# A change to a kernel

A Trainium2 kernel in raw Bass. Each change is traced through the code before it is run; then its result is given, and at the end why.

## The inputs

From the reference program:

~~~python
kernel_name = 'mk_recurrent_d1_jaxref_r4_57ef6a'
~~~

The reference program's inputs, by name, type and shape:

~~~text
L0_attn_x: float32 [4, 1024, 256]
L0_attn_Wq: float32 [256, 1024]
L0_attn_bq: float32 [1024]
L0_attn_Wkv: float32 [256, 256]
L0_attn_bkv: float32 [256]
L0_attn_Wo: float32 [1024, 256]
L0_ffn_router_w: float32 [256, 8]
L0_ffn_router_b: float32 [8]
L0_ffn_w1: float32 [8, 256, 1024]
L0_ffn_b1: float32 [8, 1024]
L0_ffn_w2: float32 [8, 1024, 256]
L0_ffn_b2: float32 [8, 256]
~~~

## The kernel

This version passes the check below. Parts that the changes do not touch are left out, as marked.

~~~python
from contextlib import ExitStack
import numpy as np
import concourse.bass as bass
from concourse import mybir
F32, F16, BF16, I32, U32 = (mybir.dt.float32, mybir.dt.float16, mybir.dt.bfloat16, mybir.dt.int32,
                            mybir.dt.uint32)
ALU, ACT, AX = mybir.AluOpType, mybir.ActivationFunctionType, mybir.AxisListType
ds = bass.ds
P = 128
WS = 64.0
EPS = 1e-5
MASKED = -3.0e38
FAR = -3.0e38
HEADS, HD = 8, 128
BLK = 256
PASSES = ((0, 0), (0, 1), (1, 0))
# ... lines 17 to 41 left out
        self.nc, self.at = nc, -(-at // 64) * 64
# ... lines 43 to 50 left out
def build(nc, x, wq, bq, wkv, bkv, wo, rw, rb, w1, b1, w2, b2, cst, pe, out):
    NB_, T, D = x.shape
    N = NB_ * T
    NT = N // P
    E, _, H = w1.shape
    DC, HT = D // P, H // P
    QT = T // P
    MOST = N // BLK
    TWIN = N // P - 1
    UNITS = 2 * N // P + E - 1
    NBLK = UNITS - TWIN
    C_TH, C_BL = C_E + E, C_E + E + 2 * MOST
    C_FU = C_BL + UNITS
    C_LN, C_TK = C_FU + NBLK, C_FU + NBLK + P
# ... lines 65 to 70 left out
    WE = 2 * W1 + 2 * W2
    B_Q, B_K = E * HT, E * HT + HEADS
    PIECES = 8
# ... lines 74 to 76 left out
    of = out.rearrange("b t d -> (b t) d").rearrange("(n p) d -> p n d", p=P)
    xp_d = nc.dram_tensor("xn_split", (N, 2 * D), F16, kind="Internal").ap()
    xp_v = xp_d.rearrange("(n p) d -> p n d", p=P)
    rows_d = nc.dram_tensor("expert_rows", (SLOTS, 2 * D), F16, kind="Internal").ap()
    y_d = nc.dram_tensor("expert_outputs", (SLOTS, D), F32, kind="Internal").ap()
    y_v = y_d.rearrange("(k p) d -> p k d", p=P)
    xT_d = nc.dram_tensor("xn_turned", (NB_ - 1, P, QT * 2 * DC * P), F16, kind="Internal").ap()
    wo_d = nc.dram_tensor("wo_split", (P, 2, HEADS, D), F16, kind="Internal").ap()
    def tensors(ctx):
        def pb(name, shape, dt):
            return ctx.enter_context(nc.psum_tensor(name, shape, dt))
        def sem(name):
            return ctx.enter_context(nc.semaphore(name))
        return pb, sem
# ... lines 91 to 94 left out
    blk_e = kept.take("blk_e", [P, NBLK], I32)
    bias = kept.take("bias", [P, E * HT + HEADS + 2], F32)
    id16 = kept.take("id16", [P, P], F16)
# ... lines 98 to 100 left out
    wkv_p = kept.take("wkv_p", [P, 2, DC, 2 * HD], F16)
# ... lines 102 to 104 left out
    rowx = [moe.take(f"rowx{i}", [P, 2 * D], F16) for i in range(4)]
    bxT = [moe.take(f"bxT{i}", [P, 2, 2 * DC, P], F16) for i in range(3)]
    table_at = moe.at - 2 * 2 * 2 * DC * P * 2
    w_at = moe.at
    w_p = moe.take("w_p", [P, E * WE], F16)
    y = [moe.take(f"y{i}", [P, 2, D], F32) for i in range(3)]
    wo_b = moe.take("wo_b", [P, 2, 2, D], F16)
# ... lines 112 to 119 left out
    half = Arena(nc, x_at + NT * D * 2)
    w_raw.append(half.take("a_w_raw1", [P, PIECES, 512], F32))
    assert half.at <= raw_end
    xTb_next = top.take("xTb_next", [P, QT, 2 * DC, P], F16)
    wq_late = top.take("wq_late", [P, 2 * DC * HEADS * HD], F16)
    whole = ExitStack()
    wl = [whole.enter_context(nc.semaphore(f"w_loaded{i}")) for i in range(2)]
    ws_, wh_, wd_ = (whole.enter_context(nc.semaphore(s)) for s in ("w_scaled", "w_high", "w_done"))
# ... lines 128 to 133 left out
    y_o = [whole.enter_context(nc.semaphore(f"y_stored{i}")) for i in range(3)]
    xk_ = whole.enter_context(nc.semaphore("xT_kept"))
    wk_ = whole.enter_context(nc.semaphore("wo_kept"))
    ld = [whole.enter_context(nc.semaphore(f"rows_in{i}")) for i in range(3)]
    eu_ = whole.enter_context(nc.semaphore("e_up"))
    AHEAD = 8
# ... lines 140 to 151 left out
    PLAIN = TWIN - (NBLK - TWIN)
    ORDER = list(range(PLAIN)) + [b for j in range(NBLK - TWIN) for b in (PLAIN + j, TWIN + j)]
# ... lines 154 to 156 left out
    FLOW = [m for n in range(NBLK) for m in units_of(n)]
    def places_of(n):
        at = sum(len(units_of(k)) for k in range(n))
        return range(at, at + len(units_of(n)))
    def loaded(n):
        return sum(16 * len(units_of(k)) for k in range(2, n + 1) if k % 3 == n % 3)
    def load(eng, n):
        if n >= 3:
            eng.wait_ge(eu_, 4 * (n - 3) + 4)
        for t, m in enumerate(places_of(n)):
# ... lines 167 to 186 left out
    def halves(p):
# ... lines 188 to 199 left out
        at = e * WE + 2 * W1 + (part - 4) * 4 * D
        both = w_p[:, at:at + 4 * D].rearrange("p (g b d) -> p b g d", b=2, d=D)
        return both[:, 0], both[:, 1], D
    def split(eng, p):
# ... lines 204 to 210 left out
        eng.tensor_scalar(full, full, WS, 1.0, ALU.mult, ALU.mult).then_inc(ws_, 1)
# ... lines 212 to 218 left out
    def first_low(eng, q):
        hi, lo, _ = halves(q)
        eng.wait_ge(wh0_, q + 1)
        eng.scalar_tensor_tensor(lo, raw_of(q), WS, hi, ALU.mult, ALU.subtract).then_inc(wd_, 1)
    def put_wo(eng, i):
        eng.dma_start(wo_d[:, :, 2 * i:2 * i + 2, :], wo_b[:, :, :, :]).then_inc(wk_, 16)
    with whole:
        front(nc, locals())
        attention(nc, locals())
GROUPS = ((7,), (6, 0), (5, 1), (4, 2), (3,))
BUF = (0, 1, 0, 1, 2)
BACK = (3, 3, 2, 2, 5)
PAIRS = (3, 0, 2, 1)
# ... lines 232 to 239 stand in the diff
        for k in range(5 * heads):
            n, i = k // 5, k % 5
            b = n // HEADS
            job, bank = None, "J"
            if n == 0:
                job, bank = (("V", 0, 0), ("V", 0, 1), ("Q", 2, 0), ("Q", 2, 1), None)[i], ("J", "O0", "O1", "J", "")[i]
            elif i in (0, 2) and n + 2 < heads:
# ... lines 247 to 253 left out
    def issued(self, k):
        return sum(1 for s in self.at if s < k)
    def turned(self, q):
        return sum(1 for p in range(q + 1) if self.order[p][0] != "V")
# ... lines 258 to 261 left out
def routing(v, ctx, sem, psU):
    T, QT, D, DC, E, NT, NBLK, UNITS, MOST, TWIN = (v[k] for k in ("T", "QT", "D", "DC", "E", "NT", "NBLK", "UNITS", "MOST", "TWIN"))
    SC, HT, PIECES, CW, C_TH, C_BL, C_FU, C_LN, C_TK, C_TRI, TRI = (v[k] for k in ("SC", "HT", "PIECES", "CW", "C_TH", "C_BL", "C_FU", "C_LN", "C_TK", "C_TRI", "TRI"))
    pos, who, gate, blk_e, bias, id16, idb, maskb, pe_sb = (v[k] for k in (
        "pos", "who", "gate", "blk_e", "bias", "id16", "idb", "maskb", "pe_sb"))
# ... lines 267 to 275 left out
    def sb(name, shape, dt):
        return area.take("a_" + name, shape, dt)
    c_sb = sb("tables", [P, CW], F32)
    x_all = v["x_all"]
    xp = sb("xp", [P, NT, 2, D], F16)
    xT = sb("xT", [P, NT - QT, 2 * DC, P], F16)
    dead = Arena(v["nc"], v["x_at"])
    oh_r = dead.take("a_oh_r", [P, CHUNKS, P, PER], F16)
    assert dead.at <= v["x_at"] + NT * D * 2
    oh_q = sb("oh_q", [P, CHUNKS, UNITS, PER], F16)
    L, L2, slot = (sb(s, [P, NT, E], F32) for s in ("L", "L2", "slot"))
    both, oh = (sb(s, [P, 2, NT, E], F32) for s in ("both", "oh"))
    cand, oh0, oh1 = both[:, 0], oh[:, 0], oh[:, 1]
    tri16 = sb("tri16", [P, PARTS, TRI], F16)
    tot16 = sb("tot16", [P, PARTS * P], F16)
    over = Arena(v["nc"], v["table_at"])
    lane16 = over.take("a_lane16", [P, P, PER], F16)
    unit16 = over.take("a_unit16", [P, UNITS, PER], F16)
    assert over.at <= v["w_at"]
    ids16 = sb("ids16", [P, NT], F16)
    r16 = sb("r16", [P, COLS], F16)
    q16 = sb("q16", [P, COLS], F16)
    up16 = sb("up16", [P, P], F16)
    one16 = sb("one16", [P, P], F16)
# ... lines 300 to 303 left out
    rw_p = sb("rw_p", [P, 2, DC, E], F16)
# ... lines 305 to 307 left out
    M16 = sb("M16", [P, NT * E], F16)
    m_ = [sb(f"m{i}", [P, NT], F32) for i in range(2)]
    at_ = sb("at", [P, 2, NT], F32)
# ... lines 311 to 315 left out
    cmpb = sb("cmpb", [P, max(NBLK, 2 * MOST) * E], F32)
    bf = sb("bf", [P, 2, NBLK], F32)
# ... lines 318 to 325 left out
    s_x = [sem(f"x_loaded{i}") for i in range(LOADS)]
    s_w = [sem(f"w_in{i}") for i in range(4)]
    (s_c, s_ct, s_br, s_pe, s_z, s_one, s_bn, s_var, s_sd, s_rs, s_xn, s_xh, s_ld, s_t, s_ea, s_ed, s_cc, s_tab) = map(sem, (
        "tables_in", "prefix_table_in", "biases_in", "positions_in", "zeroed", "ones", "stats", "variance", "std", "rstd",
        "xn", "xn_hi", "xn_lo", "turned", "out_by_act", "out_by_dve", "casts", "tables_cast"))
    (s_b, s_bz, s_rh, s_rl, s_lg, s_ch, s_pos, s_diff, s_pick, s_tot, s_t16, s_cnt, s_e, s_oh, s_sp) = map(sem, (
        "bias_turned", "bias_kept", "rw_hi", "rw_lo", "logits", "chain", "slots_known",
        "top_diff", "picked", "totals", "totals_kept", "counted", "exp_diff", "one_hot", "slots_placed"))
    def before(p, some):
        return sum(1 for i in range(p + 1) if i in some)
    def turned(p):
        return xTb_next[:, 2 * p:2 * p + 2] if p < QT // 2 else xT[:, 2 * p - QT:2 * p - QT + 2]
# ... lines 338 to 344 left out
    def on_tensor(eng):
        def turn(p):
# ... lines 347 to 349 left out
            bank = turn_bank[p % 4].bitcast(F16)
            for t in range(2):
                for h in range(2):
                    for c in range(DC):
                        at = (4 * t + 2 * h + c) * P
                        mm = eng.transpose(bank[:, at:at + P], xp[:, 2 * p + t, h, c * P:(c + 1) * P], id16[:, :])
            mm.then_inc(s_t, 1)
        def logits(p):
# ... lines 358 to 360 left out
            for i in range(2):
                t, k = 2 * p + i, 0
                for a, b in PASSES:
                    for c in range(DC):
                        mm = eng.matmul(psL[:, t * E:(t + 1) * E], turned(p)[:, i, 2 * a + c, :], rw_p[:, b, c, :],
                                        start=(k == 0), stop=(k == 3 * DC - 1))
                        k += 1
            if p == TWOS - 1:
                mm.then_inc(s_lg, 1)
        def counts():
            eng.wait_ge(s_one, 1)
            eng.wait_ge(s_pick, 1)
            for h in range(PARTS):
                mm = eng.matmul(psJ[:, h * P:(h + 1) * P], M16[:, h * P:(h + 1) * P], one16[:, :], start=True, stop=True)
            mm.then_inc(s_tot, 1)
# ... lines 376 to 380 left out
        def place(s):
            eng.wait_ge(s_oh, s + 1)
            for j in range(PER):
                mm = eng.matmul(psJ[:, 0:UNITS], oh_r[:, s, :, j], oh_q[:, s, :, j],
                                start=(s == 0 and j == 0), stop=(s == CHUNKS - 1 and j == PER - 1))
            if s == CHUNKS - 1:
                mm.then_inc(s_sp, 1)
# ... lines 388 to 401 left out
    def on_scalar(eng):
        def high(p):
            eng.wait_ge(s_xn, p + 1)
            sl = slice(2 * p, 2 * p + 2)
            eng.activation(xp[:, sl, 0, :], x_all[:, sl, :], ACT.Copy).then_inc(s_xh, 1)
        def out(p):
            eng.wait_ge(s_t, p + 1)
            eng.activation(turned(p).rearrange("p t h n -> p (t h n)"), turn_bank[p % 4].bitcast(F16), ACT.Copy).then_inc(s_ea, 1)
# ... lines 410 to 413 left out
        for dst, src in ((rw_s[:, :, :], rw.rearrange("(c p) e -> p c e", p=P)),
# ... lines 415 to 418 left out
            eng.dma_start(dst, src).then_inc(s_br, 16)
# ... lines 420 to 423 left out
        for dst, src in ((id16[:, :], c_sb[:, 0:P]), (idb[:, :], c_sb[:, 0:P]), (maskb[:, :], c_sb[:, P:2 * P]),
                         (up16[:, :], c_sb[:, 2 * P:3 * P])):
            eng.activation(dst, src, ACT.Copy).then_inc(s_cc, 1)
        eng.wait_ge(s_br, 80)
        eng.activation(rw_p[:, 0], rw_s[:, :, :], ACT.Copy, scale=WS).then_inc(s_rh, 1)
        for k in range(2):
            sl = slice(k * HALF, (k + 1) * HALF)
            for p in range(k * TWOS // 2, (k + 1) * TWOS // 2):
                if p == k * TWOS // 2:
                    eng.wait_ge(s_var, k + 1)
                    eng.activation(rs[:, 0, sl], mv[:, sl, 1], ACT.Sqrt, bias=eps[:, :]).then_inc(s_sd, 1)
                high(p)
                if p >= 2 and p - 2 not in OUT_DVE:
                    out(p - 2)
                if p == 7:
                    eng.wait_ge(s_b, 1)
                    eng.activation(bias[:, 0:E * HT], psJ[:, 0:E * HT], ACT.Copy).then_inc(s_bz, 1)
                    eng.activation(bias[:, E * HT:ROWS - 1], psJ[:, E * HT:ROWS - 1], ACT.Copy, scale=SC).then_inc(s_bz, 1)
                    eng.activation(bias[:, ROWS - 1:], psJ[:, ROWS - 1:ROWS], ACT.Copy).then_inc(s_bz, 1)
# ... lines 443 to 446 left out
        for dst, src in ((tri16[:, :, :], c_sb[:, C_TRI:].rearrange("p (h t) -> p h t", t=TRI)),
                         (lane16[:, :, :], lanes.unsqueeze(2).to_broadcast([P, P, PER])),
                         (unit16[:, :, :], units.unsqueeze(2).to_broadcast([P, UNITS, PER])), (ids16[:, :], ids)):
            eng.activation(dst, src, ACT.Copy).then_inc(s_tab, 1)
# ... lines 451 to 458 left out
    def on_vector(eng):
# ... lines 460 to 470 left out
        def variance(n1, sl):
# ... lines 472 to 475 left out
            step(eng.tensor_scalar(mv[:, sl, 0], mv[:, sl, 0], 0.5, None, ALU.mult))
            link(eng.tensor_tensor(rs[:, 1, sl], rs[:, 1, sl], rs[:, 1, sl], ALU.mult))
            link(eng.tensor_scalar(rs[:, 1, sl], rs[:, 1, sl], 0.25, None, ALU.mult))
            eng.scalar_tensor_tensor(mv[:, sl, 1], rs[:, 2, sl], 1.0 / D, rs[:, 1, sl], ALU.mult, ALU.add).then_inc(s_var, 1)
        def rstd(k, sl):
# ... lines 481 to 483 left out
            link(eng.tensor_tensor(rs[:, 3, sl], rs[:, 2, sl], rs[:, 2, sl], ALU.mult))
            link(eng.tensor_tensor(rs[:, 3, sl], rs[:, 3, sl], rs[:, 1, sl], ALU.mult))
            link(eng.tensor_scalar(rs[:, 3, sl], rs[:, 3, sl], -0.5, 1.5, ALU.mult, ALU.add))
            eng.tensor_tensor(rs[:, 0, sl], rs[:, 2, sl], rs[:, 3, sl], ALU.mult).then_inc(s_rs, 1)
            eng.wait_ge(s_rs, k)
        def normal(p):
            for t in (2 * p, 2 * p + 1):
                a = eng.tensor_scalar(x_all[:, t, :], x_all[:, t, :], mv[:, t, 0:1], rs[:, 0, t:t + 1], ALU.subtract, ALU.mult)
# ... lines 492 to 496 left out
        def out(p):
            eng.wait_ge(s_t, p + 1)
            eng.tensor_copy(turned(p).rearrange("p t h n -> p (t h n)"), turn_bank[p % 4].bitcast(F16)).then_inc(s_ed, 1)
# ... lines 500 to 508 left out
        def choose(i):
            src, hot = ((L, oh0), (L2, oh1))[i]
            if i == 0:
                eng.wait_ge(s_lg, 1)
                link(eng.scalar_tensor_tensor(L[:, :, :], psL.rearrange("p (n e) -> p n e", e=E), 1.0 / WS,
                                              rbb[:, :].unsqueeze(1).to_broadcast([P, NT, E]), ALU.mult, ALU.add))
            link(eng.tensor_reduce(m_[i][:, :], src[:, :, :], AX.X, ALU.max))
            link(eng.tensor_tensor(cand[:, :, :], src[:, :, :], wide_e(m_[i][:, :]), ALU.is_lt))
            link(eng.scalar_tensor_tensor(cand[:, :, :], cand[:, :, :], float(E), numbers, ALU.mult, ALU.add))
            link(eng.tensor_reduce(ix[i][:, :], cand[:, :, :], AX.X, ALU.min))
            link(eng.tensor_tensor(hot[:, :, :], numbers, wide_e(ix[i][:, :]), ALU.is_equal))
            if i == 0:
                link(eng.scalar_tensor_tensor(L2[:, :, :], oh0[:, :, :], FAR, L[:, :, :], ALU.mult, ALU.add))
# ... lines 522 to 525 left out
        def gates():
# ... lines 527 to 529 left out
            step(eng.tensor_tensor(gate[:, 1, :], ex[:, 0, :], gate[:, 0, :], ALU.mult))
        def blocks():
# ... lines 532 to 542 left out
            step(eng.tensor_scalar(first[:, :], se[1][:, 1, E - 1:E], 2.0, 2.0 * TWIN, ALU.mult, ALU.max))
            step(eng.tensor_scalar(ends[:, :], se[1][:, 1, :], 2.0, None, ALU.mult))
            step(eng.tensor_scalar(lim[:, :], nbl[:, 1, :], float(BLK), None, ALU.mult))
            link(eng.tensor_tensor(se[0][:, :, :], se[1][:, :, :], nbl[:, :, :], ALU.subtract))
            link(eng.scalar_tensor_tensor(move[:, :], se[0][:, 0, :], first[:, :], ends[:, :], ALU.add, ALU.subtract))
        def ranks():
# ... lines 549 to 551 left out
            step(eng.scalar_tensor_tensor(slot[:, :, :], row(se[0][:, 1, :]), float(BLK), rank, ALU.mult, ALU.add))
            link(eng.tensor_tensor(cand[:, :, :], rank, row(lim[:, :]), ALU.is_ge))
            link(eng.tensor_tensor(cand[:, :, :], cand[:, :, :], row(move[:, :]), ALU.mult))
            link(eng.scalar_tensor_tensor(slot[:, :, :], cand[:, :, :], float(P), slot[:, :, :], ALU.mult, ALU.add))
        def slots():
            link(eng.tensor_tensor(both[:, :, :, :], oh[:, :, :, :], slot[:, :, :].unsqueeze(1).to_broadcast([P, 2, NT, E]), ALU.mult))
            link(eng.tensor_reduce(at_[:, :, :], both[:, :, :, :], AX.X, ALU.add))
# ... lines 559 to 561 left out
            eng.scalar_tensor_tensor(r16[:, :], q16[:, :], -float(P), at_[:, :, :].rearrange("p i n -> p (i n)"),
                                     ALU.mult, ALU.add).then_inc(s_pos, 1)
            eng.wait_ge(s_pos, 1)
        def owners():
            cb = cmpb[:, 0:NBLK * E].rearrange("p (k e) -> p k e", e=E)
            ones = NBLK - TWIN
            step(eng.tensor_scalar(last[:, :], se[1][:, 0, :], first[:, :], None, ALU.add))
            link(eng.tensor_tensor(cb, c_sb[:, C_FU:C_FU + NBLK].unsqueeze(2).to_broadcast([P, NBLK, E]),
                                   ends[:, :].unsqueeze(1).to_broadcast([P, NBLK, E]), ALU.is_ge))
            link(eng.tensor_reduce(bf[:, 0, :], cb, AX.X, ALU.add))
            link(eng.tensor_tensor(cb[:, 0:ones], c_sb[:, C_FU + TWIN:C_FU + NBLK].unsqueeze(2).to_broadcast([P, ones, E]),
                                   last[:, :].unsqueeze(1).to_broadcast([P, ones, E]), ALU.is_ge))
            step(eng.tensor_reduce(bf[:, 1, TWIN:], cb[:, 0:ones], AX.X, ALU.add))
            link(eng.scalar_tensor_tensor(bf[:, 0, :], bf[:, 0, :], float(E), bf[:, 0, :], ALU.is_lt, ALU.mult))
            link(eng.tensor_tensor(bf[:, 0, TWIN:], bf[:, 0, TWIN:], bf[:, 1, TWIN:], ALU.add))
            eng.tensor_scalar(blk_e[:, :], bf[:, 0, :], float(E - 1), None, ALU.min).then_inc(v["own_"], 1)
        def one_hots(s):
# ... lines 579 to 583 left out
            eng.tensor_tensor(oh_q[:, s], oh_q[:, s], ids16[:, c:c + PER].unsqueeze(1).to_broadcast([P, UNITS, PER]),
                              ALU.mult).then_inc(s_oh, 1)
# ... lines 586 to 593 left out
        for g in (5, 6, 7):
            stats(g)
            if g == 5:
                eng.wait_ge(s_rh, 1)
                eng.scalar_tensor_tensor(rw_p[:, 1], rw_s[:, :, :], WS, rw_p[:, 0], ALU.mult, ALU.subtract).then_inc(s_rl, 1)
# ... lines 599 to 632 left out
    def on_sync(eng):
# ... lines 634 to 639 left out
        for g in range(4):
            low_done(eng, 4 * g + 3)
            eng.dma_start(xp_v[:, g * QT:(g + 1) * QT, :], xp[:, g * QT:(g + 1) * QT].rearrange("p n h d -> p n (h d)")).then_inc(xs_, 16)
# ... lines 643 to 647 left out
        for b in range(3):
# ... lines 649 to 651 left out
            eng.dma_start(xT_d[b], xT[:, b * QT:(b + 1) * QT].rearrange("p t h n -> p (t h n)")).then_inc(v["xk_"], 16)
# ... lines 653 to 655 left out
def experts(v, ctx, sem, psU, psY):
    D, DC, E, HT, H, W1, W2, WE, NBLK, UNITS = (v[k] for k in ("D", "DC", "E", "HT", "H", "W1", "W2", "WE", "NBLK", "UNITS"))
    blk_e, bias, w_p, bxT, b2, y_v, ld, up_ = (v[k] for k in ("blk_e", "bias", "w_p", "bxT", "b2", "y_v", "ld", "eu_"))
# ... lines 659 to 661 left out
    wd_, PIECES, AHEAD, QT, y_o, y = (v[k] for k in ("wd_", "PIECES", "AHEAD", "QT", "y_o", "y"))
    R, U, PAIR = 2 * P, 6, HT // 2
    area = Arena(v["nc"], v["moe_at"])
    sb = area.take
    b2b = sb("b2b", [P, E * D], F32)
    h32 = [sb(f"h32_{i}", [P, 2, R], F32) for i in range(4)]
    hp = [sb(f"hp{i}", [P, 2, HT, R], F16) for i in range(2)]
    assert area.at <= v["top_at"]
    b_l = sem("b2_in")
    (rl_, hh_, hl_, dn_, yb_) = map(sem, ("e_relu", "e_hi", "e_lo", "e_down", "e_rows"))
# ... lines 672 to 692 left out
    def on_tensor(eng):
# ... lines 694 to 696 left out
        def up(n, g, k):
            w, tiles = PAIR * n + g // 2, len(units_of(n))
            a, b = PASSES[k // DC]
            c = k % DC
            mm = eng.matmul(psU[w % U][:, g % 2, 0:tiles * P].rearrange("p (t r) -> p t r", t=tiles),
                            weight(n, a * W1 + c * H + g * P, P), bxT[n % 3][:, 0:tiles, 2 * b + c, :],
                            start=(k == 0), stop=(k == 3 * DC - 1))
            if g % 2 and k == 3 * DC - 1:
                mm.then_inc(up_, 1)
        def down(n, t, g, k):
            a, b = PASSES[k]
            mm = eng.matmul(psY[n % 2][:, t, :], hp[n % 2][:, a, g, t * P:(t + 1) * P],
                            weight(n, 2 * W1 + (2 * g + b) * D, D),
                            start=(g == 0 and k == 0), stop=(g == HT - 1 and k == 2))
            if t == len(units_of(n)) - 1 and g == HT - 1 and k == 2:
                mm.then_inc(dn_, 1)
        def rooms(n, g):
            if n < NBLK and g % 2 == 0 and PAIR * n + g // 2 >= U:
# ... lines 715 to 719 left out
        for n in range(NBLK + 1):
            if n < NBLK:
# ... lines 722 to 731 left out
            even = n < NBLK and twin and len(units_of(n)) == 2
            for g in range(HT):
# ... lines 734 to 741 left out
                for k in range(3 * DC):
                    if 0 < n < NBLK and not even:
# ... lines 744 to 748 left out
                known = min(NBLK, n + 2 + max(0, n - 8))
                if g in (2, PAIR) and len(es) < known - (g == 2):
                    es.append(expert(eng, len(es)))
    def on_scalar(eng):
        def store(n):
            eng.wait_ge(yb_, n + 1)
            m, tiles = units_of(n)[0], len(units_of(n))
            eng.dma_start(y_v[:, m:m + tiles, :], y[n % 3][:, 0:tiles, :]).then_inc(y_o[n % 3], 16)
        eng.wait_ge(v["own_"], 1)
        for n in range(NBLK):
            e = expert(eng, n)
            rows = len(units_of(n)) * P
            for q in range(PAIR):
# ... lines 762 to 765 left out
                for g in range(2):
                    a = eng.activation(h32[w % 4][:, g, 0:rows], psU[w % U][:, g, 0:rows], ACT.Relu,
                                       bias=bias[:, ds(e * HT + 2 * q + g, 1)], scale=1.0 / WS)
# ... lines 769 to 771 left out
            if n + 3 < NBLK:
# ... lines 773 to 775 left out
        for n in range(NBLK - 2, NBLK):
            store(n)
    def on_vector(eng):
# ... lines 779 to 788 left out
        def rows(n):
# ... lines 790 to 792 left out
            if n >= 3:
                eng.wait_ge(y_o[n % 3], 16 * (n // 3))
            eng.wait_ge(dn_, n + 1)
            tiles = len(units_of(n))
            eng.scalar_tensor_tensor(y[n % 3][:, 0:tiles, :], psY[n % 2][:, 0:tiles, :], 1.0 / WS,
                                     b2b[:, ds(e * D, D)].unsqueeze(1).to_broadcast([P, tiles, D]),
                                     ALU.mult, ALU.add).then_inc(yb_, 1)
# ... lines 800 to 802 left out
        for n in range(NBLK):
# ... lines 804 to 807 left out
        rows(NBLK - 2)
        rows(NBLK - 1)
# ... lines 810 to 821 left out
def front(nc, v):
    with ExitStack() as ctx:
        def sem(name):
            return ctx.enter_context(nc.semaphore(name))
        psU = [ctx.enter_context(nc.psum_tensor(f"psU{i}", [P, 2, 2 * P], F32)) for i in range(6)]
        psY = [ctx.enter_context(nc.psum_tensor(f"psY{i}", [P, 2, 2 * P], F32)) for i in range(2)]
        route, expert = routing(v, ctx, sem, psU), experts(v, ctx, sem, psU, psY)
        block = ctx.enter_context(nc.Block())
        @block.tensor
        def _(eng):
# ... lines 832 to 834 left out
        def _(eng):
# ... lines 836 to 838 left out
        def _(eng):
# ... lines 840 to 842 left out
        def _(eng):
            route[3](eng)
            expert[3](eng)
        @block.sync
        def _(eng):
            route[4](eng)
            expert[4](eng)
def attention(nc, v):
    T, QT, D, DC, E, NT, NBLK, UNITS = (v[k] for k in ("T", "QT", "D", "DC", "E", "NT", "NBLK", "UNITS"))
# ... lines 852 to 858 stand in the diff
    jobs = Jobs(NH)
    B_V, X_PARTS = B_K + 1, 8
    seq = list(range(TILES, NT)) + list(range(TILES))
    turn_of = {c: s for s, c in enumerate(seq)}
    with ExitStack() as ctx:
        area = Arena(nc, v["late_at"])
        def pb(name, shape, dt):
            return ctx.enter_context(nc.psum_tensor("b_" + name, shape, dt))
        def sem(name):
            return ctx.enter_context(nc.semaphore("b_" + name))
        def sb(name, shape, dt):
            return area.take("b_" + name, shape, dt)
        many = 2
        kp = [sb(f"kp{i}", [P, 2, T], F16) for i in range(2)]
        vp = [sb(f"vp{i}", [P, 2, QT, HD], F16) for i in range(2)]
        xr = [sb(f"x_row{i}", [P, D], F32) for i in range(3)]
        xTb = [v["xTb_next"], sb("xTb_other", [P, QT, 2 * DC, P], F16)]
        wo_p = sb("wo", [P, 2, HEADS, D], F16)
        q_at = area.at
        Q = [sb(f"Q{i}", [P, 2, T], F16) for i in range(3)]
        ph = [sb(f"ph{i}", [P, 2 * T], F16) for i in range(4)]
        yg = [sb(f"yg{i}", [P, 2, D], F32) for i in range(3)]
        fb = [sb(f"f{i}", [P, D], F32) for i in range(2)]
# ... lines 882 to 888 stand in the diff
        assert area.at <= v["top_at"]
        over = Arena(nc, q_at)
# ... lines 891 to 902 stand in the diff
        yl = [sem(f"y_in{i}") for i in range(3)]
        xq = [sem(f"x_in{i}") for i in range(3)]
        xo = [sem(f"x_out{i}") for i in range(3)]
# ... lines 906 to 911 stand in the diff
        @block.tensor
        def _(eng):
            def proj(out, lhs, rhs):
                k = 0
                for a, b in PASSES:
                    for c in range(DC):
                        mm = eng.matmul(out, lhs(a, c), rhs(b, c), start=(k == 0), stop=(k == 3 * DC - 1))
                        k += 1
                return mm
            def project(kind, m, j, bank):
# ... lines 922 to 925 left out
                if kind == "V":
                    for t in range(4):
                        mm = proj(bank[:, t * P:(t + 1) * P], lambda a, c: xb[:, 4 * j + t, 2 * a + c, :],
                                  lambda a, c: wkv_p[:, a, c, HD:2 * HD])
                    return mm
# ... lines 931 to 933 left out
            def scores(n, i):
                k = 5 * n + i
                if k == 0:
                    eng.wait_ge(pl_, 4)
                if k == 5:
                    eng.wait_ge(pl_, 6)
                if k >= BACK[i]:
                    eng.wait_ge(ex_, k - BACK[i] + 1)
                if i == 0 and n >= 2:
                    eng.wait_ge(jl_, jobs.count("Q", n))
                if i == 0 and n and n % HEADS == 0:
                    eng.wait_ge(jl_, jobs.count("K", n // HEADS))
                if i == 4 and k - 3 in jobs.at and jobs.bank[jobs.at[k - 3]] == "S":
                    eng.wait_ge(jl_, jobs.at[k - 3] + 1)
                kb = kp[n // HEADS % many]
                for u in GROUPS[i]:
                    o = GROUP_OF[u][1]
                    w_all = (u + 1) * P
                    for lo in range(0, w_all, 512):
                        w = min(512, w_all - lo)
                        last = lo + w == w_all
                        dst = psS[BUF[i]][:, (o + lo) // 512, (o + lo) % 512:(o + lo) % 512 + w]
                        for kk, (a, c) in enumerate(PASSES):
                            mm = eng.matmul(dst, Q[n % 3][:, a, u * P:(u + 1) * P], kb[:, c, lo:lo + w],
                                            start=(kk == 0), stop=(kk == 2 and not last))
                        if last:
# ... lines 960 to 984 stand in the diff
                    for kk, (a, e) in enumerate(PASSES):
                        mm = eng.matmul(psJ[:, 0:D], outs[b % many][:, a, h, t * P:(t + 1) * P], wo_p[:, e, h, :],
                                        start=(h == 0 and kk == 0), stop=(h == HEADS - 1 and kk == 2))
                mm.then_inc(om_, 1)
            def rows_out(j, h0, h1):
                ob = outs[(NH // HEADS - 1) % many]
                for i in (2 * j, 2 * j + 1):
                    dst = row_bank[j][:, (i % 2) * D:(i % 2 + 1) * D]
                    for h in range(h0, h1):
                        for kk, (a, e) in enumerate(PASSES):
                            mm = eng.matmul(dst, ob[:, a, h, i * P:(i + 1) * P], wo_p[:, e, h, :],
                                            start=(i == 2 * j and h == 0 and kk == 0),
                                            stop=(i == 2 * j + 1 and h == HEADS - 1 and kk == 2))
                if h1 == HEADS:
                    mm.then_inc(ob_, 1)
            for c, (kind, m, j) in enumerate((("K", 0, 0), ("K", 0, 1), ("Q", 0, 0), ("Q", 0, 1), ("Q", 1, 0), ("Q", 1, 1))):
                project(kind, m, j, pre_bank[c]).then_inc(pm_, 1)
            for n in range(NH):
                for i in range(5):
                    k = 5 * n + i
                    scores(n, i)
                    if n and i:
                        values(n - 1, i - 1)
                    if k in jobs.at:
                        q = jobs.at[k]
                        if jobs.freed(q):
                            eng.wait_ge(jl_, jobs.freed(q))
                        if jobs.bank[q] == "S":
                            eng.wait_ge(ex_, 5 * n)
                        if n == 0:
                            eng.wait_ge(pl_, {"J": 4, "O0": 5, "O1": 6}[jobs.bank[q]])
                        if i == 0 and n >= HEADS + 2:
                            eng.wait_ge(ot_, n - HEADS - 1)
                        project(*jobs.order[q], job_bank[jobs.bank[q]]).then_inc(jm_, 1)
# ... lines 1019 to 1040 stand in the diff
            def expo(k):
                eng.wait_ge(mx_, k + 1)
                if k >= 3:
                    eng.wait_ge(lo_, k - 2)
                for x, u in enumerate(GROUPS[k % 5]):
                    i, o, w = wide(u)
                    at = 2 * (k % 4) + x
# ... lines 1048 to 1060 stand in the diff
                if kind == "V":
                    eng.wait_ge(jm_, q + 1)
                    eng.activation(vp[m % many][:, 0, 4 * j:4 * j + 4, :], bank.rearrange("p (t n) -> p t n", n=P),
                                   ACT.Copy, scale=1.0 / WS).then_inc(jh_, 1)
                else:
                    dst, col = (kp[m % many], B_K) if kind == "K" else (Q[m % 3], B_Q + m % HEADS)
                    eng.wait_ge(jp_, jobs.turned(q))
                    eng.activation(dst[:, 0, j * 512:(j + 1) * 512], bank, ACT.Identity,
                                   bias=bias[:, col:col + 1]).then_inc(jh_, 1)
            def high(k):
                eng.wait_ge(rc_, k + 1)
                if k >= 4:
                    eng.wait_ge(tp[k % 4], landed(k - 4))
                for x, u in enumerate(GROUPS[k % 5]):
                    _, o, w = wide(u)
                    at = 2 * (k % 4) + x
                    a = eng.activation(ph[k % 4][:, 2 * o:2 * o + w], pr[k % 3][:, o:o + w], ACT.Copy, scale=rrec[:, at:at + 1])
                a.then_inc(ha_, 1)
# ... lines 1079 to 1084 left out
            def next_x(b, part):
                if b >= 2 and part == 0:
                    eng.wait_ge(jm_, jobs.count("Q", HEADS * (b - 1) - 1))
# ... lines 1088 to 1092 left out
                eng.activation(thb[s % 2][:, :], fb[s % 2][:, :], ACT.Tanh, scale=0.5).then_inc(th_, 1)
            for c, (kind, m, j) in enumerate((("K", 0, 0), ("K", 0, 1), ("Q", 0, 0), ("Q", 0, 1), ("Q", 1, 0), ("Q", 1, 1))):
                eng.wait_ge(pt_, c + 1)
                dst, col = (kp[0], B_K) if kind == "K" else (Q[m], B_Q + m)
                eng.activation(dst[:, 0, j * 512:(j + 1) * 512], pre_bank[c], ACT.Identity,
                               bias=bias[:, col:col + 1]).then_inc(pa_, 1)
            for k in range(LAST + 2):
# ... lines 1100 to 1111 stand in the diff
                    if i == 1:
                        weigh(seq[n - 1])
                    if i == 3:
# ... lines 1115 to 1122 stand in the diff
                eng.wait_ge(pm_, c + 1)
                eng.scalar_tensor_tensor(pre_bank[c], pre_bank[c], SC / WS, pe_sb[:, j * 512:(j + 1) * 512],
                                         ALU.mult, ALU.add).then_inc(pt_, 1)
            def pre_low(c, dst, col, j):
                eng.wait_ge(pa_, c + 1)
                eng.scalar_tensor_tensor(dst[:, 1, j * 512:(j + 1) * 512], pre_bank[c], bias[:, col:col + 1],
                                         dst[:, 0, j * 512:(j + 1) * 512], ALU.add, ALU.subtract).then_inc(pl_, 1)
            def maxima(k):
                eng.wait_ge(sc_, k + 1)
                for x, u in enumerate(GROUPS[k % 5]):
                    i, o, w = wide(u)
# ... lines 1134 to 1136 left out
                a.then_inc(mx_, 1)
            def job_positions(q):
                kind, m, j = jobs.order[q]
                if kind != "V":
                    bank = job_bank[jobs.bank[q]]
                    eng.wait_ge(jm_, q + 1)
                    eng.scalar_tensor_tensor(bank, bank, SC / WS, pe_sb[:, j * 512:(j + 1) * 512],
                                             ALU.mult, ALU.add).then_inc(jp_, 1)
            def job_low(q):
                kind, m, j = jobs.order[q]
                bank = job_bank[jobs.bank[q]]
                eng.wait_ge(jh_, q + 1)
                if kind == "V":
                    sl = slice(4 * j, 4 * j + 4)
                    eng.scalar_tensor_tensor(vp[m % many][:, 1, sl, :], bank.rearrange("p (t n) -> p t n", n=P), 1.0 / WS,
                                             vp[m % many][:, 0, sl, :], ALU.mult, ALU.subtract).then_inc(jl_, 1)
                else:
                    dst, col = (kp[m % many], B_K) if kind == "K" else (Q[m % 3], B_Q + m % HEADS)
                    sl = slice(j * 512, (j + 1) * 512)
                    eng.scalar_tensor_tensor(dst[:, 1, sl], bank, bias[:, col:col + 1], dst[:, 0, sl],
                                             ALU.add, ALU.subtract).then_inc(jl_, 1)
            def reciprocals(k):
                eng.wait_ge(ex_, k + 1)
# ... lines 1160 to 1180 stand in the diff
                eng.wait_ge(u0_, s + 1)
                eng.scalar_tensor_tensor(fb[s % 2][:, :], yg[s % 3][:, 1, :], gate[:, 1, c:c + 1], fb[s % 2][:, :],
                                         ALU.mult, ALU.add).then_inc(f_, 1)
            def gated(c):
                s = turn_of[c]
                eng.wait_ge(th_, s + 1)
                if 2 <= c < TILES:
                    eng.wait_ge(oa_, c - 1)
                dst = Gb[c % 2][:, :] if c < TILES else GD[:, c - TILES, :]
                eng.scalar_tensor_tensor(dst, thb[s % 2][:, :], 1.0, fb[s % 2][:, :], ALU.add, ALU.mult).then_inc(G_, 1)
            def o_gated(c):
                g = Gb[c % 2][:, :]
                eng.wait_ge(G_, turn_of[c] + 1)
                eng.wait_ge(om_, c + 1)
                eng.scalar_tensor_tensor(g, psJ[:, 0:D], 0.5 / WS, g, ALU.mult, ALU.mult).then_inc(ot_, 1)
# ... lines 1196 to 1199 left out
                    pre_low(c - 1, *pre[c - 1])
            pre_low(5, *pre[5])
            for k in range(LAST + 2):
                n, i = k // 5, k % 5
                if i == 0 and n >= HEADS + 2:
                    o_gated(n - HEADS - 2)
                if k - 1 in jobs.at:
# ... lines 1207 to 1214 stand in the diff
                    job_low(jobs.at[k - 1])
                if k >= 2:
                    low(k - 2)
                if k < LAST and n:
                    if i == 2:
                        whole_f(seq[n - 1])
                    if i == 4:
                        gated(seq[n - 1])
            def closing(s):
                j = PAIRS[s]
                g = GD[:, 2 * j:2 * j + 2, :].rearrange("p i d -> p (i d)")
                eng.wait_ge(ob_, s + 1)
                eng.scalar_tensor_tensor(g, row_bank[j], 0.5 / WS, g, ALU.mult, ALU.mult).then_inc(of_, 1)
            whole_f(TILES - 1)
# ... lines 1229 to 1239 stand in the diff
            eng.wait_ge(xf_, 16)
            eng.wait_ge(of_, 4)
# ... lines 1242 to 1257 stand in the diff
                    eng.wait_ge(f_, s - 2)
                for i in range(2):
                    eng.indirect_dma_start(yg[s % 3][:, i, :], None, y_d, bass.IndirectOffsetOnAxis(ap=pos[:, i, c:c + 1], axis=0)
                                           ).then_inc(yl[s % 3], 16)
            def added(c):
                eng.wait_ge(ot_, c + 1)
                eng.wait_ge(xq[c % 3], 16 * (c // 3 + 1))
                eng.tensor_tensor(xr[c % 3][:, :], Gb[c % 2][:, :], xr[c % 3][:, :], ALU.add).then_inc(oa_, 1)
            for i, o in enumerate(v["y_o"]):
# ... lines 1267 to 1274 stand in the diff
                    fetch(seq[n])
            added(TILES - 1)
            eng.wait_ge(xf_, 16)
            for s in range(3):
                j = PAIRS[s]
                eng.wait_ge(of_, s + 1)
                eng.tensor_tensor(fin[:, 2 * j:2 * j + 2, :], GD[:, 2 * j:2 * j + 2, :], fin[:, 2 * j:2 * j + 2, :],
                                  ALU.add).then_inc(fo_, 1)
        @block.sync
        def _(eng):
            def turn(k):
                i, n = k % 5, k // 5
                eng.wait_ge(lo_, k + 1)
                if n:
# ... lines 1289 to 1295 stand in the diff
            def inputs(c):
                if c >= 3:
                    eng.wait_ge(xo[c % 3], 16 * (c // 3))
                eng.dma_start(xr[c % 3][:, :], xf[:, c, :]).then_inc(xq[c % 3], 16)
            eng.wait_ge(v["wk_"], 64)
            eng.dma_start(wo_p[:, :, :, :], v["wo_d"]).then_inc(wol, 16)
            for k in range(LAST + 2):
                n, i = k // 5, k % 5
                if k >= 2:
                    turn(k - 2)
                if i == 1 and n >= HEADS + 1:
                    inputs(n - HEADS - 1)
                if i == 3 and n >= HEADS + 2:
                    stored(n - HEADS - 2)
            eng.wait_ge(sc_, LAST)
            eng.dma_start(fin[:, :, :], xf[:, TILES:, :]).then_inc(xf_, 16)
            for c in (TILES - 2, TILES - 1):
                stored(c)
            for s in range(4):
                j = PAIRS[s]
# ... lines 1316 to 1342 left out
~~~

## The check

Each version is built for the chip and then run in the instruction-level simulator with its race detector on. The run must end, and the outputs must be finite and agree with the reference within bounds. A version can fail by a data race, a semaphore race, a deadlock, NaN or inf, wrong values, a read of memory that it has not written, or a refusal by the build. The simulator fills memory that was never written with NaN and refuses most reads of bytes that still belong to an earlier tile.

## Change 1, to the kernel above

~~~diff
--- before.py
+++ after.py
@@ -232,8 +232,6 @@
 GROUP_OF = {u: (i, sum(w + 1 for w in g[:g.index(u)]) * P) for i, g in enumerate(GROUPS) for u in g}
 def landed(k):
     return 16 * sum(len(GROUPS[j % 5]) for j in range(k % 4, k + 1, 4))
-def shared(k, some):
-    return sum(1 for j in range(k + 1) if j % 5 in some)
 class Jobs:
     def __init__(self, heads):
         self.at, self.order, self.bank = {}, [], []
@@ -852,7 +850,6 @@
     SC, HT, B_Q, B_K, W1, W2, WE, PIECES = (v[k] for k in ("SC", "HT", "B_Q", "B_K", "W1", "W2", "WE", "PIECES"))
     pos, gate, bias, idb, maskb, pe_sb = (v[k] for k in ("pos", "gate", "bias", "idb", "maskb", "pe_sb"))
     wkv_p, xT_d, y_d, xf, of, wq_p = (v[k] for k in ("wkv_p", "xT_d", "y_d", "xf", "of", "wq_late"))
-    BY_ACT = (0, 2)
     NH = 4 * HEADS
     TILES = NT - QT
     LAST = 5 * NH
@@ -882,7 +879,7 @@
         thb = [sb(f"th{i}", [P, D], F32) for i in range(2)]
         Gb = [sb(f"G{i}", [P, D], F32) for i in range(2)]
         outs = [sb(f"outs{i}", [P, 2, HEADS, T], F16) for i in range(2)]
-        pT = [sb(f"pT{u}", [P, 2 * (u + 1), P], F16) for u in range(QT)]
+        pT = [sb(f"pT{g}", [P, 2 * (4 * g + 3), P], F16) for g in range(QT // 2)]
         pr = [sb(f"pr{i}", [P, T], F32) for i in range(3)]
         nmax, rsum, rrec = (sb(s, [P, 8], F32) for s in ("nmax", "rsum", "rrec"))
         GD = sb("G_last", [P, QT, D], F32)
@@ -891,12 +888,13 @@
         fin = over.take("b_x_last", [P, QT, D], F32)
         psS = [pb("psS0", [P, 2, 512], F32), pb("psS1", [P, 2, 512], F32), pb("psS2", [P, 1, 512], F32)]
         psO = [pb(f"psO{i}", [P, 512], F32) for i in range(2)]
+        o_bank = [t[:, :].rearrange("p (g q) -> p g q", q=2 * P) for t in psO]
         psJ = pb("psJ", [P, 512], F32)
         row_bank = [psS[0][:, 0, :], psS[0][:, 1, :], psS[1][:, 0, :], psS[1][:, 1, :]]
         pre_bank = [psS[1][:, 0, :], psS[1][:, 1, :], psS[2][:, 0, :], psJ[:, :], psO[0][:, :], psO[1][:, :]]
         job_bank = {"J": psJ[:, :], "O0": psO[0][:, :], "O1": psO[1][:, :], "S": psS[2][:, 0, :]}
-        (pm_, pt_, pa_, pl_, sc_, mx_, ex_, rc_, ha_, hb_, lo_, pv_, ah_, al_, jm_, jp_, jh_, jl_, om_, ob_, of_) = map(sem, (
-            "pre_matmul", "pre_unscaled", "pre_hi", "pre_lo", "scores", "maxima", "exponentials", "reciprocals", "p_hi_act", "p_hi_pool", "p_lo",
+        (pm_, pt_, pa_, pl_, sc_, mx_, ex_, rc_, ha_, lo_, pv_, ah_, al_, jm_, jp_, jh_, jl_, om_, ob_, of_) = map(sem, (
+            "pre_matmul", "pre_unscaled", "pre_hi", "pre_lo", "scores", "maxima", "exponentials", "reciprocals", "p_hi", "p_lo",
             "values", "o_hi", "o_lo", "job_matmul", "job_pe", "job_hi", "job_lo", "o_rows", "bank_rows", "bank_out"))
         tp = [sem(f"turned{i}") for i in range(4)]
         xl = [sem(f"xT_in{i}") for i in range(2)]
@@ -906,6 +904,9 @@
         u0_, f_, th_, G_, ot_, oa_, xf_, fo_, fl_, wol = map(sem, (
             "f_first", "f_whole", "f_tanh", "f_gated", "o_gated", "o_added", "x_last_in", "last_out", "last_pair_out", "wo_in"))
         block = ctx.enter_context(nc.Block())
+        def o_half(n, half, a):
+            o = outs[n // HEADS % many][:, a, n % HEADS, :].rearrange("p (g q) -> p g q", q=2 * P)
+            return o[:, 1:3, :] if half else o[:, 0:4:3, :]
         def wide(u):
             i, o = GROUP_OF[u]
             return i, o, (u + 1) * P
@@ -960,25 +961,30 @@
                             mm = eng.matmul(dst[:, w - P:w], idb[:, :], maskb[:, :], start=False, stop=True)
                 mm.then_inc(sc_, 1)
             def values(n, s):
-                w, g = 4 * n + s, PAIRS[s]
-                if w >= 2:
-                    eng.wait_ge(al_, w - 1)
+                g = PAIRS[s]
+                if n and s % 2 == 0:
+                    eng.wait_ge(al_, 2 * (n - 1) + s // 2 + 1)
                 if n % HEADS == 0 and s == 0:
                     eng.wait_ge(jl_, jobs.count("Q", 2) if n == 0 else jobs.count("V", n // HEADS))
                 vb = vp[n // HEADS % many]
                 for u in (2 * g, 2 * g + 1):
                     k = 5 * n + GROUP_OF[u][0]
                     eng.wait_ge(tp[k % 4], landed(k))
-                    for j in range(u + 1):
-                        for kk, (a, c) in enumerate(PASSES):
-                            mm = eng.matmul(psO[w % 2][:, (u % 2) * P:(u % 2 + 1) * P], vb[:, a, j, :], pT[u][:, c * (u + 1) + j, :],
-                                            start=(j == 0 and kk == 0), stop=(j == u and kk == 2))
+                u, dst = 2 * g, o_bank[s // 2][:, g // 2, :]
+                for kk, (a, c) in enumerate(PASSES):
+                    eng.matmul(dst[:, P:2 * P], vb[:, a, u + 1, :], pT[g][:, 2 * (u + 1) + c * (u + 2) + u + 1, :],
+                               start=(kk == 0), stop=False)
+                both = dst.rearrange("p (t q) -> p t q", q=P)
+                for j in range(u + 1):
+                    for kk, (a, c) in enumerate(PASSES):
+                        at, hop = c * (u + 1) + j, 2 * (u + 1) + c
+                        mm = eng.matmul(both, vb[:, a, j, :], pT[g][:, at:at + hop + 1:hop, :], start=False, stop=(j == u and kk == 2))
                 mm.then_inc(pv_, 1)
             def o_tile(c):
                 t, b = c % QT, c // QT
                 if c == 0:
                     eng.wait_ge(wol, 16)
-                eng.wait_ge(al_, 4 * HEADS * (b + 1))
+                eng.wait_ge(al_, 2 * HEADS * (b + 1))
                 if c:
                     eng.wait_ge(ot_, c)
                 for h in range(HEADS):
@@ -1019,22 +1025,25 @@
                     if i == 4 and n > HEADS:
                         eng.wait_ge(jl_, jobs.issued(k + 1))
                         o_tile(n - HEADS - 1)
+            eng.wait_ge(ex_, LAST - 2)
+            eng.wait_ge(al_, 2 * (NH - 2))
+            rows_out(0, 0, HEADS - 2)
             o_tile(TILES - 1)
             eng.wait_ge(ex_, LAST - 1)
-            eng.wait_ge(al_, 4 * (NH - 1))
+            eng.wait_ge(al_, 2 * (NH - 1))
+            rows_out(0, HEADS - 2, HEADS - 1)
             rows_out(3, 0, HEADS - 1)
-            rows_out(0, 0, HEADS - 1)
             values(NH - 1, 0)
             values(NH - 1, 1)
             rows_out(2, 0, HEADS - 1)
+            eng.wait_ge(al_, 2 * (NH - 1) + 1)
             for s in (0, 1):
-                eng.wait_ge(al_, 4 * (NH - 1) + s + 1)
                 rows_out(PAIRS[s], HEADS - 1, HEADS)
             values(NH - 1, 2)
             values(NH - 1, 3)
             rows_out(1, 0, HEADS - 1)
+            eng.wait_ge(al_, 2 * NH)
             for s in (2, 3):
-                eng.wait_ge(al_, 4 * (NH - 1) + s + 1)
                 rows_out(PAIRS[s], HEADS - 1, HEADS)
         @block.scalar
         def _(eng):
@@ -1048,13 +1057,11 @@
                     a = eng.activation(pr[k % 3][:, o:o + w], psS[BUF[i]][:, :, :].rearrange("p a n -> p (a n)")[:, o:o + w], ACT.Exp,
                                        bias=nmax[:, at:at + 1], accum_out=rsum[:, at:at + 1])
                 a.then_inc(ex_, 1)
-            def o_high(n, s):
-                g = PAIRS[s]
-                if n >= 2 * HEADS and n % HEADS == 0 and s == 0:
+            def o_high(n, half):
+                if n >= 2 * HEADS and n % HEADS == 0 and half == 0:
                     eng.wait_ge(om_, n - HEADS)
-                eng.wait_ge(pv_, 4 * n + s + 1)
-                eng.activation(outs[n // HEADS % many][:, 0, n % HEADS, 2 * g * P:2 * (g + 1) * P],
-                               psO[(4 * n + s) % 2][:, 0:2 * P], ACT.Identity, bias=bias[:, B_V:B_V + 1]).then_inc(ah_, 1)
+                eng.wait_ge(pv_, 4 * n + 2 * half + 2)
+                eng.activation(o_half(n, half, 0), o_bank[half], ACT.Identity, bias=bias[:, B_V:B_V + 1]).then_inc(ah_, 1)
             def job_high(q):
                 kind, m, j = jobs.order[q]
                 bank = job_bank[jobs.bank[q]]
@@ -1100,12 +1107,12 @@
                 n, i = k // 5, k % 5
                 if k - 1 in jobs.at:
                     job_high(jobs.at[k - 1])
-                if 1 <= k <= LAST and (k - 1) % 5 in BY_ACT:
+                if 1 <= k <= LAST:
                     high(k - 1)
                 if k < LAST:
                     expo(k)
-                    if n and i:
-                        o_high(n - 1, i - 1)
+                    if n and i in (2, 4):
+                        o_high(n - 1, i // 4)
                 if k < LAST and i in (1, 3) and n % HEADS < 4 and n + HEADS < NH:
                     next_x(n // HEADS + 1, n % HEADS * 2 + i // 2)
                 if k < LAST and n:
@@ -1115,8 +1122,8 @@
                         tanh(seq[n - 1])
             weigh(TILES - 1)
             tanh(TILES - 1)
-            for s in range(4):
-                o_high(NH - 1, s)
+            for half in range(2):
+                o_high(NH - 1, half)
         @block.vector
         def _(eng):
             def unscale(c, j):
@@ -1160,21 +1167,16 @@
                 at = slice(2 * (k % 4), 2 * (k % 4) + len(GROUPS[k % 5]))
                 eng.reciprocal(rrec[:, at], rsum[:, at]).then_inc(rc_, 1)
             def low(k):
-                if k % 5 in BY_ACT:
-                    eng.wait_ge(ha_, shared(k, BY_ACT))
-                else:
-                    eng.wait_ge(hb_, k + 1 - shared(k, BY_ACT))
+                eng.wait_ge(ha_, k + 1)
                 for x, u in enumerate(GROUPS[k % 5]):
                     _, o, w = wide(u)
                     at = 2 * (k % 4) + x
                     a = eng.scalar_tensor_tensor(ph[k % 4][:, 2 * o + w:2 * o + 2 * w], pr[k % 3][:, o:o + w], rrec[:, at:at + 1],
                                                  ph[k % 4][:, 2 * o:2 * o + w], ALU.mult, ALU.subtract)
                 a.then_inc(lo_, 1)
-            def o_low(n, s):
-                g = PAIRS[s]
-                eng.wait_ge(ah_, 4 * n + s + 1)
-                o = outs[n // HEADS % many][:, :, n % HEADS, 2 * g * P:2 * (g + 1) * P]
-                eng.scalar_tensor_tensor(o[:, 1], psO[(4 * n + s) % 2][:, 0:2 * P], bias[:, B_V:B_V + 1], o[:, 0],
+            def o_low(n, half):
+                eng.wait_ge(ah_, 2 * n + half + 1)
+                eng.scalar_tensor_tensor(o_half(n, half, 1), o_bank[half], bias[:, B_V:B_V + 1], o_half(n, half, 0),
                                          ALU.add, ALU.subtract).then_inc(al_, 1)
             def whole_f(c):
                 s = turn_of[c]
@@ -1207,8 +1209,8 @@
                     job_positions(jobs.at[k - 1])
                 if 1 <= k <= LAST:
                     reciprocals(k - 1)
-                if k <= LAST and (k - 1) // 5 >= 1 and (k - 1) % 5:
-                    o_low((k - 1) // 5 - 1, (k - 1) % 5 - 1)
+                if 6 <= k <= LAST and (k - 1) % 5 in (2, 4):
+                    o_low((k - 1) // 5 - 1, (k - 1) % 5 // 4)
                 if k < LAST:
                     maxima(k)
                 if k - 1 in jobs.at:
@@ -1229,11 +1231,9 @@
             gated(TILES - 1)
             o_gated(TILES - 1)
             o_low(NH - 1, 0)
-            o_low(NH - 1, 1)
             closing(0)
             closing(1)
-            o_low(NH - 1, 2)
-            o_low(NH - 1, 3)
+            o_low(NH - 1, 1)
             closing(2)
             closing(3)
             j = PAIRS[3]
@@ -1242,16 +1242,6 @@
             eng.tensor_tensor(fin[:, 2 * j:2 * j + 2, :], GD[:, 2 * j:2 * j + 2, :], fin[:, 2 * j:2 * j + 2, :], ALU.add).then_inc(fl_, 1)
         @block.gpsimd
         def _(eng):
-            def high(k):
-                eng.wait_ge(rc_, k + 1)
-                if k >= 4:
-                    eng.wait_ge(tp[k % 4], landed(k - 4))
-                for x, u in enumerate(GROUPS[k % 5]):
-                    _, o, w = wide(u)
-                    at = 2 * (k % 4) + x
-                    a = eng.tensor_scalar(ph[k % 4][:, 2 * o:2 * o + w], pr[k % 3][:, o:o + w], rrec[:, at:at + 1], 1.0,
-                                          ALU.mult, ALU.mult)
-                a.then_inc(hb_, 1)
             def fetch(c):
                 s = turn_of[c]
                 if s >= 3:
@@ -1267,8 +1257,6 @@
                 eng.wait_ge(o, 16 * len(range(i, NBLK, 3)))
             for k in range(LAST + 3):
                 n, i = k // 5, k % 5
-                if 1 <= k <= LAST and (k - 1) % 5 not in BY_ACT:
-                    high(k - 1)
                 if i == 1 and n >= HEADS + 2:
                     added(n - HEADS - 2)
                 if i == 3 and n < NH:
@@ -1289,7 +1277,8 @@
                     eng.wait_ge(pv_, 4 * (n - 1) + (1, 2, 3, 4, 4)[i])
                 for u in GROUPS[i]:
                     _, o, w = wide(u)
-                    eng.dma_start_transpose(pT[u][:, :, :], ph[k % 4][:, 2 * o:2 * o + 2 * w]).then_inc(tp[k % 4], 16)
+                    at = u % 2 * 2 * u
+                    eng.dma_start_transpose(pT[u // 2][:, at:at + 2 * (u + 1), :], ph[k % 4][:, 2 * o:2 * o + 2 * w]).then_inc(tp[k % 4], 16)
             def stored(c):
                 eng.wait_ge(oa_, c + 1)
                 eng.dma_start(of[:, c, :], xr[c % 3][:, :]).then_inc(xo[c % 3], 16)
~~~

### Trace

1. The hunks, in order.
 - `shared` and `BY_ACT` go; `hb_` goes and `ha_` becomes the only "p_hi" count.
 - `pT`: eight tensors per tile become four per pair, `[P, 2*(4g+3), P]`.
 - `o_bank` views each `psO` as two 256-column blocks; `o_half` views `outs` as two blocks of 256.
 - `values`: bank is `s // 2`, `al_` counts halve, the two tiles of a pair share matmuls, and `start` sits on the diagonal block of the odd tile.
 - `o_tile`: `al_` target 2*HEADS*(b+1).
 - Tail on tensor: `rows_out(0, ...)` is cut in three, with the first part moved ahead of `o_tile(TILES-1)`.
 - `o_high`, `o_low`: twice per head; calls at i in (2, 4).
 - `high` for every k on the scalar engine; the GpSimd copy and its calls are removed.
 - `turn`: destination offset in the paired `pT`.

2. `pT` layout. Even tile u=2g takes 2(u+1)=4g+2 rows; odd tile takes 4g+4; the sum 8g+6 equals 2(4g+3). In `turn`, `at = u % 2 * 2 * u`: u=7 gives 14, and tile 6 fills 0..13; 14+16=30=2*(15). u=1 gives 2, 2+4=6. No overlap. The byte offset is a multiple of 256, which meets the 32-byte rule the Trainium skill gives for DMA transpose. Total rows: 6+14+22+30=72, and before 2+4+...+16=72, so SBUF does not grow.

3. Do the operands of `values` pick the right rows? Take g=3, u=6. High rows of tile 6: 0..6, low 7..13; tile 7: high 14..21, low 22..29. Diagonal matmul: `2*(u+1) + c*(u+2) + u + 1` is 21 for c=0 and 29 for c=1, with key tile 7. Correct. Paired matmul: c=0, j=0: at=0, hop=14, rows 0 and 14; c=1, j=6: at=13, hop=15, rows 13 and 28. Slice end 29 is within 30. For g=0: c=1, j=0: at=1, hop=3, rows 1 and 4; tile 1 has high 2..3 and low 4..5. Correct. Tile u needs keys 0..u and tile u+1 needs 0..u+1, which is exactly covered.

4. Do the written bits work with one `start`? The Trainium skill (PSUM) says a first matmul clears bits over the whole 2 KiB bank in its quadrants, data kept, and later matmuls add where set and overwrite where clear. The diagonal matmul starts at columns 128..255 of the block and sets them. The first `both` matmul overwrites columns 0..127 (clear) and adds on 128..255 (set). Both then accumulate. s=0 (g=3, block 1) is finished before s=1 (g=0, block 0) clears the bank again; its data stays and nothing more is added to it. s=2 (g=2, block 1) and s=3 (g=1, block 0) do the same in bank 1. `rows_out` already needs whole-bank clearing, with its second column half unstarted. The stop falls on the matmul at j==u, kk==2, the last one. The outputs cover 256 columns, inside one bank, and a 3-D output with a 3-D moving operand is also the form in `up`.

5. `o_half` against `o_bank`. Half 0: `o[:, 0:4:3, :]` is groups 0 and 3; bank 0 block 0 holds g=0, block 1 holds g=3. Half 1: groups 1, 2; bank 1 blocks 0, 1 hold g=1, g=2. Shapes are all [P, 2, 256]. `o_low` has one PSUM tensor input and one SBUF input, legal on VectorE.

6. Bank reuse. `values(n, 0)` waits `al_` >= 2(n-1)+1, reached by `o_low(n-1, 0)`; `values(n, 2)` waits 2(n-1)+2, by `o_low(n-1, 1)`. `o_low` waits `ah_`, so both readers are over. s=1 and s=3 share the bank of their predecessor; does a reader enter between? `o_high` waits `pv_` >= 4n+2*half+2, so only after both. For n=0 the wait on `jl_` for `jobs.count("Q", 2)` covers the V and Q jobs that used O0 and O1 at k=1, 2. No collision.

7. Do the halves deadlock? Slot k=5n+2: tensor issues scores, then `values(n-1, 1)`; scalar runs `expo(k)`, then `o_high(n-1, 0)`; vector at k+1 runs `o_low(n-1, 0)` before `maxima(k+1)`. `values(n-1, 1)` needs groups 5(n-1)+1 and +2, old ones. Slot 5n+4: `values(n-1, 3)` needs group 5(n-1)+4, turned on sync at loop 5n+1 after `low(5n-1)` in vector loop 5n+1. That is earlier than the vector loop that waits on it. Last in-loop: k=LAST gives `o_low(NH-2, 1)`, matching scalar k=LAST-1. The `om_` wait at n=16 needs 8; `o_tile(7)` is at n=16, i=4, before scalar's n=17, i=2.

8. `high` entirely on scalar. `high(k-1)` waits `rc_` >= k from `reciprocals(k-1)`, which vector runs before `maxima(k)` and which needs only `expo(k-1)`, already issued. It also waits for `turn(k-5)`, whose `pv_` condition is a slot at or before k-4. No cycle. `low(k)` now waits `ha_` >= k+1; ticks run 0..LAST-1, and the last, `high(LAST-1)`, comes at k=LAST. `pr[k%3]` is refilled by `expo(k+3)` after `lo_` >= k+1, which follows `ha_`. `ph[k%4]` is rewritten after `landed(k-4)`. `rrec` of k-4 is last read by `low(k-4)`, and `reciprocals(k)` waits `ex_` >= k+1, from `expo(k)`, which had waited `lo_` >= k-2.

9. What went with the GpSimd block? Its `rc_` waits also paced `fetch`. `fetch` keeps `f_` >= s-2 for s>=3, and `whole_f` waits `u0_`, so both readers of `yg` are done. The first three write unused buffers; the `over` arena's `fin` (8 KiB at `q_at`) lies inside Q's 12 KiB, not in `yg`. The `y_o` waits still precede the gathers. `added` has its own `ot_` and `xq` waits.

10. `turn` waits `pv_` of 4(n-1)+(1,2,3,4,4)[i]. i=0 tile 7 needs s=0; i=1 tiles 6, 0 need s=1; i=2 tiles 5, 1 need s=2; i=3 tiles 4, 2 need s=3; i=4 tile 3 needs s=3. All met, even if a strided read counted as its whole span, because any write into a pair's tensor waits for that pair's own matmuls.

11. Tail. `ex_` >= LAST-2 covers k=LAST-3, which is i=2, the last user of `psS[0]`, so `row_bank[0]` is free. `al_` >= 2(NH-2) is `o_low(NH-3, 1)`, so heads 0..5 of the batch are stored. Head 6 follows `al_` >= 2(NH-1). `ex_` >= LAST-1 frees `psS[1]`. `o_tile` uses `psJ`, another bank, between the parts. `al_` >= 2(NH-1)+1 covers g=3 and g=0, the pairs of s=0, 1; 2NH covers g=2 and 1. On vector, `o_low(NH-1, 0)`, closing 0, 1, `o_low(NH-1, 1)`, closing 2, 3 match that sequence: `ob_` 1 and 2 come after the first `al_`, and `values(NH-1, 2)` needs only 2(NH-2)+2. `o_gated(TILES-1)` needs `om_` 24, issued before these waits. No cycle.

12. Weighing. No counter, index or bank failed. The riskiest new access is the mixed overwrite-and-add matmul into `both`; it closes on the `start=(kk == 0)` of the diagonal matmul, which clears the bank. The residual risk is stepped slicing by the builder, and accumulation tracking, which the printed lines do not show. The forecast is a pass.

Verdict before the run: it passes the check (chance of passing: 84 in 100).

### Result

The version failed with a data race.

~~~text
RaceCondition: Single-core race (core 0)
WRITE(b_pT2_22668) without proper synchronization with prior op READ(y2_71) that updates y_stored2 to 208, but this WRITE only waited on y_stored2 >= 192. Both are SDMA packets (numbered per (queue, engine) ring, over the whole run, in the order their producers registered them): prior is packets on HWDGE queue of Activation (qActDynamicHW) engines 0,1,2,3,4,5,6,7,8,9,10,11,12,13,14,15 (#113 on engine 0); current is packets on HWDGE queue of SP (qSPDynamicHW) engines 0,1,2,3,4,5,6,7,8,9,10,11,12,13,14,15 (#156 on engine 0): different DMA queues, and nothing but a waited semaphore orders packets [cut]
Prior Instruction I-19974 : ACT DMACopy wait:S[e_rows]>=39 out=[dt.float32@expert_outputs_set+1966080:[[256, 128], [32768, 2], [1, 256]]] in=[dt.float32@y2_71_set:[[512, 128], [256, 2], [1, 256]]] queue=qActDynamicHW mode=Copy oob_is_err=True cce_op=AluOpType.bypass single_packet=False ant_dge_precooked=True  update:S[y_stored2]+=16
Current Instruction I-31925 :  SP DmaTransposeAnt wait:S[b_p_lo]>=3 out=[dt.float16@b_pT2_22668_set+1280:[[2816, 128], [128, 12], [1, 128]]] in=[dt.float16@b_ph2_22653_set:[[2048, 128], [1, 1536]]] tile_src_rows=16 tile_src_cols=128  update:S[b_turned2]+=16
~~~

## Trying a fix

SP's `turn(2)` writes tile 5 into `pT[2]`: offset 1280 is `at` = 10 rows of 128. Those bytes overlap `y[2]`, which Activation's `store(38)` still reads. `y_stored2` ends at 16*13 = 208; `rows(38)` waited only for 192. Row offsets, 30 to 42, are unchanged, so the pairing is not at fault. Formerly Pool waited for every `y_o`, then ran `high(1)`; `hb_` released `low(1)`, hence `lo_` >= 2 and this turn. Moving `high` to scalar broke that chain, while Pool's waits now guard only its own work. The final counts must precede the turns that write over the `y` buffers. Sync issues them all, so waits for all three `y` buffers belong before its loop. `values` and hence `o_high` follow through `tp`; Pool keeps its waits for `fetch`. The message is cut after the queue explanation.

~~~diff
--- before.py
+++ after.py
@@ -1289,4 +1289,6 @@
             eng.wait_ge(v["wk_"], 64)
             eng.dma_start(wo_p[:, :, :, :], v["wo_d"]).then_inc(wol, 16)
+            for i, o in enumerate(v["y_o"]):
+                eng.wait_ge(o, 16 * len(range(i, NBLK, 3)))
             for k in range(LAST + 2):
                 n, i = k // 5, k % 5
~~~

Every transpose now follows the last store from each `y` buffer, including 208 on `y_stored2`. The stores were issued in the earlier block, so the waits add no cycle, and no count or space changes. `ph[1]` also lost its Pool ordering, but the overlap places the three `y` buffers within the `pT` range. The main risk is a hidden fault in the paired matmuls or the tail, which the run had not reached. Chance of passing: 82 in 100.

The patched version stopped with an error in the simulator.

~~~text
RuntimeError: I-22863: start=False matmul into b_psO0 accumulates into some of its elements and overwrites others (their has_written bits differ): an earlier matmul of the group wrote a different footprint
~~~

### A second try, on top of the first

The race message is gone and the run got as far as a matmul into `b_psO0`: the first cause held, and its race had hidden this fault. In `values`, `psO[0]` serves s=0 and s=1. The diagonal matmul starts the bank, sets columns 128..255 of its block and leaves 0..127 clear. The first matmul into `both`, j=0 and kk=0, spans all 256 with `start=False`: it overwrites half and adds to half, which the simulator refuses. Trace step 4 accepted that, and `psO[1]` has the same sequence. Every instruction needs uniform bits. Starting with `both` sets all 256 columns; the remaining pairs and then the diagonal only add. This is the order `scores` uses for its mask, with no extra matmul. The diagonal must come last, take the stop and carry `pv_`.

~~~diff
--- before.py
+++ after.py
@@ -972,12 +972,12 @@
                     eng.wait_ge(tp[k % 4], landed(k))
                 u, dst = 2 * g, o_bank[s // 2][:, g // 2, :]
-                for kk, (a, c) in enumerate(PASSES):
-                    eng.matmul(dst[:, P:2 * P], vb[:, a, u + 1, :], pT[g][:, 2 * (u + 1) + c * (u + 2) + u + 1, :],
-                               start=(kk == 0), stop=False)
                 both = dst.rearrange("p (t q) -> p t q", q=P)
                 for j in range(u + 1):
                     for kk, (a, c) in enumerate(PASSES):
                         at, hop = c * (u + 1) + j, 2 * (u + 1) + c
-                        mm = eng.matmul(both, vb[:, a, j, :], pT[g][:, at:at + hop + 1:hop, :], start=False, stop=(j == u and kk == 2))
+                        eng.matmul(both, vb[:, a, j, :], pT[g][:, at:at + hop + 1:hop, :], start=(j == 0 and kk == 0), stop=False)
+                for kk, (a, c) in enumerate(PASSES):
+                    mm = eng.matmul(dst[:, P:2 * P], vb[:, a, u + 1, :], pT[g][:, 2 * (u + 1) + c * (u + 2) + u + 1, :],
+                                    start=False, stop=(kk == 2))
                 mm.then_inc(pv_, 1)
             def o_tile(c):
~~~

The first matmul into `both` clears the bank and writes 256 columns; each later one, diagonal included, finds all its bits set. A second pair clears bits only, so the first pair's finished data stays. `mm` is the last matmul, so `pv_` still covers the pair, and counts and space stay the same. The matmul that carries the stop writes only the odd tile's columns, as the mask's writes only the last 128 in `scores`. The tail, not yet reached, is the remaining risk. Chance of passing: 87 in 100.

The patched version passed the check.

The run confirms that both faults are gone together; neither hunk was proven alone, and the version was not run on a chip. The waits cure the race. They also hold `turn(0)`, which had no such wait before, giving up its overlap with the last stores. That all three `y` buffers lie within `pT` assumes consecutive placement by the left-out `Arena`. "Every instruction needs uniform bits" is the simulator's demand on `start=False` matmuls like those here. "The diagonal must come last" is false: it need only follow the first paired matmul.

## Why change 1 failed

Two rules decide the case. By the Trainium skill's DMA page, DMAs on different queues are ordered only by a waited completion semaphore. Before the change, the `y_o` waits on GpSimd reached SP through `hb_`, `low(1)` and `lo_`. By that rule a chip is exposed too: the transpose could overwrite `y2` before it is stored, giving wrong expert rows (not run).

The second rule is the simulator's: a `start=False` matmul like those here may not add to some of its elements and overwrite others. The Trainium skill's PSUM page has the hardware decide element by element, so by that page the refused order should give the intended sums on a chip (not run). The reordering of the matmuls therefore only satisfies the simulator; the waits on SP are what cure the fault that a chip could meet.

The trace in hindsight. Step 9 went wrong. It asked "What went with the GpSimd block?" and answered for the remaining GpSimd work: "The `y_o` waits still precede the gathers." It did not follow the deleted `hb_` increments forward to `turn`.

Step 2 checked overlap only inside `pT`, not with front-stage tiles such as `y`. Step 8 checked `high` for cycles and ring reuse, not for this inherited wait. Step 12's "No counter, index or bank failed" missed it because a lost inherited wait is none of these.

Step 4's written-bits reasoning agrees with the PSUM page, but the simulator refuses the mixed matmul it accepted. Step 12 did call that access the riskiest, yet held that the clearing `start` settled it. That `start` is what left half of the block clear. The mask matmul in `scores` showed the safer order: the wide matmul first, the narrow one after it. The patched version passes with that order.

To carry over. When work moves off an engine and its semaphore is deleted, list every wait that engine had made earlier, and check that each downstream consumer of the semaphore, DMA queues reusing an earlier stage's memory included, still gets those of the waits that it needs. When matmuls of one accumulation group differ in width, check that each `start=False` matmul finds its written bits either all set or all clear. Starting with one that covers all the columns of the others ensures this, since each later one then only adds; narrow matmuls on disjoint columns, as in `rows_out`, meet it too.
